# A change to a kernel

A Trainium2 kernel in raw Bass. Each change is traced through the code before it is run; then its result is given, and at the end why.

## The inputs

The reference program's inputs, by name, type and shape:

~~~text
L0_attn_hidden_states: float32 [16, 256, 128]
L0_attn_Wq: float32 [128, 128]
L0_attn_Wk: float32 [128, 128]
L0_attn_Wv: float32 [128, 128]
L0_attn_Wg: float32 [128, 128]
L0_attn_Wo: float32 [128, 128]
L0_attn_sk_w1: float32 [128, 16]
L0_attn_sk_w2: float32 [16, 256]
L0_attn_sk_b2: float32 [256]
L0_attn_sv_w1: float32 [128, 16]
L0_attn_sv_w2: float32 [16, 256]
L0_attn_sv_b2: float32 [256]
L0_attn_gnorm_w: float32 [32]
L0_ffn_router_ln_w: float32 [128]
L0_ffn_router_ln_b: float32 [128]
L0_ffn_router_w: float32 [128, 8]
L0_ffn_router_b: float32 [8]
L0_ffn_exp_ln_w: float32 [8, 128]
L0_ffn_exp_ln_b: float32 [8, 128]
L0_ffn_w1: float32 [8, 128, 512]
L0_ffn_b1: float32 [8, 512]
L0_ffn_w2: float32 [8, 512, 128]
L0_ffn_b2: float32 [8, 128]
L0_ffn_out_ln_w: float32 [128]
L0_ffn_out_ln_b: float32 [128]
L0_c: float32 [16, 128]
L0_wmod: float32 [128, 768]
~~~

## The kernel

This version passes the check below. Parts that the changes do not touch are left out, as marked.

~~~python
import numpy as np
from contextlib import ExitStack
import concourse.bass as bass
from concourse import mybir
F32 = mybir.dt.float32
BF16 = mybir.dt.bfloat16
U32 = mybir.dt.uint32
ACT = mybir.ActivationFunctionType
ALU = mybir.AluOpType
AX = mybir.AxisListType
P = 128
NB = 16
T = 256
D = 128
H = 4
HD = D // H
M = 64
LOW = 16
NE = 8
FF = 512
NC = FF // P
NT = NB * T // P
EPS = 1e-5
CLAMP = 32.0
UNROLL = 4
LAST_LAG = 4
NC2 = 2 * NT
RW = D + 3
REGION = 2 * NB * T
PADROW = NE * REGION
SPARE = P * NC2
BTW = D + NC + 3
WBW = FF + BTW
STEPS = 12
NS = -(-(NC2 + NE - 1) // STEPS) * STEPS
NROUND = NS // STEPS
GROUPS = [(b, b + 1) for b in range(0, NB - 2, 2)] + [(NB - 2,), (NB - 1,)]
def build(nc, inp, out):
    with ExitStack() as ctx:
        def sb(name, shape, dt=F32):
            return ctx.enter_context(nc.sbuf_tensor(name, shape, dt))
        outer = ctx
        def sem(name):
            return outer.enter_context(nc.semaphore(name))
        banks = [ctx.enter_context(nc.psum_tensor(f"bank{i}", [P, 512], F32)) for i in range(8)]
        b3, b4, b5, b6, b7 = banks[3:]
# ... lines 47 to 65 left out
        mod_dram = nc.dram_tensor("mod_dram", [NB, 4 * D], F32, kind="Internal").ap()
        R_LNW, R_LNB, R_RW, R_RB, R_GN, R_C, R_B1 = 0, 8, 16, 17, 18, 32, 48
        NROW = R_B1 + NE * NC
        GA, SB_, CB, GB = 0, 1, 2, 3
# ... lines 70 to 73 left out
        xe_dram = nc.dram_tensor("xe_dram", [PADROW + NE * P, RW], F32, kind="Internal").ap()
        wb_dram = nc.dram_tensor("wb_dram", [(NE + 1) * P, WBW], F32, kind="Internal").ap()
        top, topi = sb("top", [P, NT, 8]), sb("topi", [P, NT, 8], U32)
        xrow = sb("xrow", [P, NT, RW])
        iota_e = sb("iota_e", [P, NE])
        ones_b, upper = sb("ones_b", [P, P], BF16), sb("upper", [P, P], BF16)
        CMAX = 8
        onehot, seen = sb("onehot", [P, 2, NE, 1 + CMAX], BF16), sb("seen", [P, 2, NE, 1 + CMAX], BF16)
        region_base = sb("region_base", [P, NE, CMAX], BF16)
        I32 = mybir.dt.int32
        exp_i, row_i = sb("exp_i", [1, NS], I32), sb("row_i", [1, NS], I32)
        ctx = ExitStack()
        bt_sb = sb("bt_sb", [P, NE, BTW])
        padrow = sb("padrow", [P, 2 * NE, RW])
        keep = sb("keep", [P, NE, 1 + CMAX], BF16)
        ranks = sb("ranks", [P, NE, CMAX])
        padslot, iota_p = sb("padslot", [P, NE], U32), sb("iota_p", [P, 1])
        slot, slot_f = sb("slot", [P, NC2], U32), sb("slot_f", [P, CMAX])
        count_i, ntile, tend, jump = sb("count_i", [1, NE], I32), sb("ntile", [1, NE]), sb("tend", [1, NE]), sb("jump", [1, NE])
        past, exp_f, row_f, ebase = sb("past", [1, NE, NS]), sb("exp_f", [1, NS]), sb("row_f", [1, NS]), sb("ebase", [1, NE])
        iota_j = sb("iota_j", [1, NS])
        mv1 = sb("mv1", [P, 2, 2]); st1 = sb("st1", [P, 2, 6]); ve1 = sb("ve1", [P, 2]); rs1 = sb("rs1", [P, 2])
        mv2 = sb("mv2", [P, 2, 2]); st2 = sb("st2", [P, 2, 6]); ve2 = sb("ve2", [P, 2]); rs2 = sb("rs2", [P, 2])
        mv3 = sb("mv3", [P, 2, 2]); st3 = sb("st3", [P, 2, 6]); ve3 = sb("ve3", [P, 2]); rs3 = sb("rs3", [P, 2])
        xn = sb("xn", [P, 2, 2, D])
        hT = sb("hT", [P, 2, T])
# ... lines 100 to 122 left out
        Wob = sb("Wob", [P, 2, D])
        xn2 = sb("xn2", [P, 2, D]); h2 = sb("h2", [P, 2, D]); h2a = sb("h2a", [P, 2, D])
        xhatT = sb("xhatT", [P, 2, T])
        names = """ld_x0 ld_x ld_qk ld_w ld_c ld_wmod ld_rows ld_ffn ld_b2 set_pool set_dve set_zero low2_ld vec_tp vec_rdy silu_e silu_rdy mod_mm mod_rdy mod_st q_rdy modb_ld0 modb_ld1 modb_ld2 modb_ld3
            wkT_tp out_mm pT_tp s_mm s_mm01 a_mm01 wkexp_rdy wkclip_rdy s_copied01 a_copied01 xT_tp xhatT_tp qk_mm v_mm rlog_mm lg_mm a_mm glt_mm lgtok_tp oT_mm skv_mm ms_mm
            lnz_rdy r0_rdy wk_tok_rdy s_copied hT_rdy xhatT_rdy v_rdy rlog_rdy a_copied lT_rdy eg_rdy sq_rdy wexp_rdy pexp_rdy
            rb_mm rb_rdy  rsln_rdy rs_rdy sigln_rdy sig_rdy
              ve1_rdy xn_rdy px_rdy  rz_rdy x1_rdy   ve2_rdy   h2_rdy   ve3_rdy
            xhat_rdy ropemul_rdy lg2_rdy  lgsub_rdy t1_rdy on_rdy  rsum_rdy clip_rdy z_rdy
            set_route pad_fill pad_st padslot_rdy bt_rdy wb_st oh_rdy rank_mm slot_rdy xs_st tot_mm table_rdy
            rstd1_rdy gate_rdy wob_rdy rstd2_rdy s_masked rope_rdy rstd3_rdy a_masked egc_rdy pnorm_rdy dve_chain""".split()
        S = {n: sem(n) for n in names}
        def need(eng, name, batch):
            if isinstance(batch, int) and not 0 <= batch < NB:
                return
            eng.wait_ge(S[name], batch + 1)
        def need_apart(eng, name, batch):
            eng.wait_ge(S["vec_tp"], 1)
            need(eng, name, batch)
        def live(batch):
            return not isinstance(batch, int) or 0 <= batch < NB
        def pipeline(eng, iteration):
            for i in range(NB + LAST_LAG):
                iteration(i, i % UNROLL)
        def group_ending(batch):
            for g, group in enumerate(GROUPS):
                if group[-1] == batch:
                    return g
            return None
        SENT = {b: group[-1] + 5 + n for group in GROUPS for n, b in enumerate(group)}
        def columns(g):
            return 4 * len(GROUPS[g])
        def group_tiles(g):
            return slice(2 * GROUPS[g][0], 2 * GROUPS[g][-1] + 2)
        def slot_loads(batch, slot):
            if isinstance(batch, int):
                return 16 * (batch // 4 + 1)
            return (batch - slot + 4) * 4
        block = ctx.enter_context(nc.Block())
        @block.sync
        def _(sp):
            xv = inp["x"].rearrange("b (c p) d -> p (b c) d", p=P)
            sp.dma_start(x_sb[:, 0:4, :], xv[:, 0:4, :]).then_inc(S["ld_x0"], 16)
            sp.wait_ge(S["ld_c"], 16)
            for dst, name in ((Wq, "Wq"), (Wk, "Wk")):
                sp.dma_start(dst[:], inp[name]).then_inc(S["ld_qk"], 16)
            for dst, name in ((Wqr, "Wq"), (Wkr, "Wk")):
                dv = dst[:].rearrange("p (h two c) -> p h two c", h=H, two=2)
                sv = inp[name].rearrange("p (h two c) -> p h two c", h=H, two=2)
                for half in range(2):
                    sp.dma_start(dv[:, :, half, :], sv[:, :, 1 - half, :]).then_inc(S["ld_qk"], 16)
            for dst, name in ((Wv, "Wv"), (Wg, "Wg"), (Wo, "Wo"), (cosT, "cosT"), (sinT, "sinT"), (routw, "router_w")):
                sp.dma_start(dst[:], inp[name]).then_inc(S["ld_w"], 16)
            sp.dma_start(low1[:, 0:LOW], inp["sk_w1"]).then_inc(S["ld_w"], 16)
            sp.dma_start(low1[:, LOW:2 * LOW], inp["sv_w1"]).then_inc(S["ld_w"], 16)
            sp.dma_start(rbias[:], inp["router_b"].partition_broadcast(P)).then_inc(S["ld_w"], 16)
            sp.dma_start(x_sb[:, 4:NT, :], xv[:, 4:NT, :]).then_inc(S["ld_x"], 16)
            sp.dma_start(bt_sb[:, :, B2 - FF:B2 - FF + D], inp["b2"].rearrange("e d -> (e d)").partition_broadcast(P).rearrange("p (e d) -> p e d", e=NE)).then_inc(S["ld_b2"], 16)
            sp.dma_start(w2s[:], inp["w2"].rearrange("e (c p) d -> p e c d", p=P)).then_inc(S["ld_ffn"], 16)
            sp.wait_ge(S["mod_rdy"], 2)
            sp.dma_start(mod_dram, mod_rows[:]).then_inc(S["mod_st"], 16)
            sp.wait_ge(S["mod_st"], 16)
            sp.wait_ge(S["ld_b2"], 16)
            sp.wait_ge(S["bt_rdy"], 1)
            wv = wb_dram.rearrange("(e p) w -> p e w", p=P)
            sp.dma_start(wv[:, 0:NE, FF:WBW], bt_sb[:]).then_inc(S["wb_st"], 16)
            sp.dma_start(wv[:, NE, FF:WBW], bt_sb[:, NE - 1, :]).then_inc(S["wb_st"], 16)
            def iteration(i, k):
                if live(i):
                    need(sp, "h2_rdy", i - 4)
                    if isinstance(i, int):
                        src = mod_dram[i, 0:3 * D]
                    else:
                        src = mod_dram[bass.ds(i, 1), 0:3 * D].squeeze(0)
                    sp.dma_start(modb[:, k, :], src.partition_broadcast(P)).then_inc(S[f"modb_ld{k}"], 16)
                if i == 3:
                    sp.dma_start(wb_dram[0:NE * P, 0:FF], inp["w1"].rearrange("e p i -> (e p) i")).then_inc(S["wb_st"], 16)
                    sp.dma_start(wb_dram[NE * P:(NE + 1) * P, 0:FF], inp["w1"][NE - 1]).then_inc(S["wb_st"], 16)
            pipeline(sp, iteration)
            sp.wait_ge(S["wb_st"], 64)
            sp.wait_ge(S["pad_fill"], 16)
            sp.wait_ge(S["xs_st"], 16 * NC2)
        N_QK, N_W = 6, 9
        @block.gpsimd
        def _(pool):
            def gate_step(a, k):
                need(pool, "sig_rdy", a)
                nc.gpsimd.tensor_tensor(gate[:, k, :], g_sb[:, k % 2, :], eg[:, k % 2, :], ALU.mult).then_inc(S["gate_rdy"], 1)
            nc.gpsimd.memset(ident[:], 1.0).then_inc(S["set_pool"], 1)
            nc.gpsimd.memset(headmean[:], 1.0 / HD).then_inc(S["set_pool"], 1)
            nc.gpsimd.memset(halves[:], -0.5).then_inc(S["set_pool"], 1)
            nc.gpsimd.memset(headmask[:], 1.0).then_inc(S["set_pool"], 1)
            pool.wait_ge(S["set_pool"], 4)
            nc.gpsimd.affine_select(out=ident[:], in_=ident[:], compare_op=ALU.is_equal, fill=0.0, base=0,
                                    pattern=[[-1, P]], channel_multiplier=1).then_inc(S["set_pool"], 1)
            for n, hm in enumerate((headmean[:].rearrange("p (h c) -> p h c", h=H), headmask[:])):
                w = hm.shape[2]
                nc.gpsimd.affine_select(out=hm, in_=hm, compare_op=ALU.is_ge, fill=0.0, base=0,
                                        pattern=[[-HD, H], [0, w]], channel_multiplier=1).then_inc(S["set_pool"], 1)
                pool.wait_ge(S["set_pool"], 6 + 2 * n)
                nc.gpsimd.affine_select(out=hm, in_=hm, compare_op=ALU.is_ge, fill=0.0, base=HD - 1,
                                        pattern=[[HD, H], [0, w]], channel_multiplier=-1).then_inc(S["set_pool"], 1)
            small = dict(allow_small_or_imprecise_dtypes=True)
            nc.gpsimd.memset(padrow[:], 0.0)
            nc.gpsimd.memset(upper[:], -1.0)
            nc.gpsimd.memset(ones_b[:], 1.0)
            nc.gpsimd.memset(keep[:], 1.0).then_inc(S["set_route"], 1)
            pool.wait_ge(S["set_route"], 1)
            nc.gpsimd.iota(padrow[:, :, D], pattern=[[2 * P, 2 * NE]], base=SPARE, channel_multiplier=2, **small)
            nc.gpsimd.memset(padrow[:, :, D + 1], -1.0)
            nc.gpsimd.affine_select(out=upper[:], in_=upper[:], compare_op=ALU.is_ge, fill=0.0, base=0,
                                    pattern=[[-1, P]], channel_multiplier=1)
            nc.gpsimd.memset(keep[:, :, 0], 0.0)
            nc.gpsimd.iota(iota_e[:], pattern=[[1, NE]], base=0, channel_multiplier=0, **small)
            nc.gpsimd.iota(bt_sb[:, :, EXPERT - FF], pattern=[[1, NE]], base=0, channel_multiplier=0, **small)
            nc.gpsimd.iota(iota_p[:], pattern=[[0, 1]], base=0, channel_multiplier=1, **small)
            nc.gpsimd.iota(iota_j[:], pattern=[[1, NS]], base=0, channel_multiplier=0, **small)
            nc.gpsimd.iota(ebase[:], pattern=[[REGION, NE]], base=1 - P, channel_multiplier=0, **small)
            nc.gpsimd.memset(onehot[:, 0, :, 0], 0.0)
            nc.gpsimd.iota(region_base[:], pattern=[[REGION // P, NE], [0, CMAX]], base=0, channel_multiplier=0, **small)
            nc.gpsimd.iota(xrow[:, :, D], pattern=[[2, NT]], base=0, channel_multiplier=NC2, **small).then_inc(S["set_route"], 1)
            def scatter(batch, column):
                g = group_ending(batch) if group_ending(batch) is not None else group_ending(batch + 1)
                pool.wait_ge(S["slot_rdy"], g + 1)
                tile = 2 * batch + column // 2
                nc.gpsimd.indirect_dma_start(xe_dram, bass.IndirectOffsetOnAxis(slot[:, 4 * batch + column:4 * batch + column + 1], 0),
                                             xrow[:, tile, :], None).then_inc(S["xs_st"], 16)
            def scatter_some(i, quarter):
                for batch in (i - 5, i - 6):
                    if live(batch) and SENT[batch] == i:
                        scatter(batch, quarter)
            def iteration(i, k):
# ... lines 255 to 261 left out
                if live(c):
                    pool.wait_ge(S[f"modb_ld{kc}"], slot_loads(c, kc))
                    if isinstance(c, int) and c == 0:
                        pool.wait_ge(S["vec_rdy"], 2)
                    need(pool, "out_mm", c - 2)
                    nc.gpsimd.tensor_tensor(Wob[:, kc % 2, :], Wog[:], modb[:, kc, GA * D:(GA + 1) * D],
# ... lines 268 to 297 left out
                if live(b):
                    need(pool, "rsum_rdy", b)
                    for tile in range(2):
                        v = lgs[:, kb % 2, tile, :].rearrange("p (h m) -> p h m", h=H)
# ... lines 302 to 304 left out
            def causal01(buf):
                d = buf[:, 0:2, :].rearrange("p two (h t) -> p (two h) t", h=2)[:, :, 0:P]
                nc.gpsimd.affine_select(out=d, in_=d, compare_op=ALU.is_ge, fill=0.0, base=0, pattern=[[0, H], [1, P]], channel_multiplier=-1)
            def causal2(buf, name):
                d = buf[:, 2, :].rearrange("p (h t) -> p h t", h=H)
                nc.gpsimd.affine_select(out=d, in_=d, compare_op=ALU.is_ge, fill=0.0, base=0, pattern=[[0, H], [1, P]],
                                        channel_multiplier=-1).then_inc(S[name], 1)
            pipeline(pool, iteration)
            for column in range(4):
                scatter(NB - 1, column)
            pool.wait_ge(S["padslot_rdy"], 1)
            for e in range(NE):
                nc.gpsimd.indirect_dma_start(xe_dram, bass.IndirectOffsetOnAxis(padslot[:, e:e + 1], 0), padrow[:, e, :], None).then_inc(S["pad_st"], 16)
        @block.scalar
        def _(act):
            act.wait_ge(S["set_zero"], 1)
            rows = ((R_C, NB, "c"), (R_LNW, NE, "exp_ln_w"), (R_LNB, NE, "exp_ln_b"), (R_B1, NE * NC, "b1"), (R_RW, 1, "router_ln_w"), (R_RB, 1, "router_ln_b"))
            for r, n, name in rows:
                src = inp[name] if n > 1 else inp[name].unsqueeze(0)
                if name == "b1":
                    src = src.rearrange("e (c p) -> (e c) p", p=P)
                act.dma_start(vec_rows[r:r + n, :], src).then_inc(S["ld_c" if name == "c" else "ld_rows"], 16)
            act.dma_start(vec_rows[R_GN:R_GN + 1, :].rearrange("o (h c) -> o h c", h=H),
                          inp["gnorm_w"].unsqueeze(0).unsqueeze(1).broadcast_to([1, H, HD])).then_inc(S["ld_rows"], 16)
# ... lines 329 to 337 left out
            def iteration(i, k):
# ... lines 339 to 344 left out
                if live(e):
                    need(act, "ms_mm", e)
                    need(act, "t1_rdy", e - 1)
                    nc.scalar.activation(rs[:], b6[:, 0:T], ACT.Ln, bias=eps_col).then_inc(S["rsln_rdy"], 1)
                    need(act, "rsln_rdy", e)
                    nc.scalar.activation(rs[:], rs[:], ACT.Exp, scale=-0.5).then_inc(S["rs_rdy"], 1)
# ... lines 351 to 357 left out
                if live(a):
# ... lines 359 to 362 left out
                    nc.scalar.activation(hT[:, k % 2, :], b3[:, 0:T], ACT.Identity, bias=saT[:, bass.ds(a, 1)],
                                         scale=caT[:, bass.ds(a, 1)]).then_inc(S["hT_rdy"], 1)
                if live(d):
                    need(act, "xhatT_tp", d)
# ... lines 367 to 378 left out
                if live(d):
                    need(act, "rlog_mm", d)
                    nc.scalar.copy(rlog[:, bass.ds(d * 2, 2), :], b3[:, T:T + 2 * NE].rearrange("p (c n) -> p c n", c=2)).then_inc(S["rlog_rdy"], 1)
                if live(a):
                    need(act, "glt_mm", a)
# ... lines 384 to 409 left out
                if live(a):
                    need(act, "egc_rdy", a)
                    nc.scalar.activation(eg[:, k % 2, :], eg[:, k % 2, :], ACT.Ln, bias=1.0).then_inc(S["sigln_rdy"], 1)
                    need(act, "sigln_rdy", a)
                    nc.scalar.activation(eg[:, k % 2, :], eg[:, k % 2, :], ACT.Exp, scale=-1.0).then_inc(S["sig_rdy"], 1)
                if i == 0:
                    act.wait_ge(S["set_route"], 2)
                    act.dma_start(xe_dram[PADROW:PADROW + NE * P, :].rearrange("(n p) w -> p n w", p=P), padrow[:, NE:2 * NE, :]).then_inc(S["pad_fill"], 16)
            pipeline(act, iteration)
        @block.vector
        def _(dve):
            chain = [0]
            def link(ins):
                chain[0] += 1
                ins.then_inc(S["dve_chain"], 1)
                dve.wait_ge(S["dve_chain"], chain[0])
            def mark(ins):
                chain[0] += 1
                ins.then_inc(S["dve_chain"], 1)
                return chain[0]
# ... lines 430 to 439 left out
            link(nc.vector.tensor_copy(vecT[:, 0:NROW], b3[:, 0:NROW]))
            nc.vector.tensor_copy(cT[:, 0, :], vecT[:, R_C:R_C + NB]).then_inc(S["vec_rdy"], 1)
            dve.wait_ge(S["silu_e"], 1)
            link(nc.vector.tensor_scalar(cT[:, 1, :], cT[:, 1, :], 1.0, None, ALU.add))
# ... lines 444 to 446 left out
            nc.vector.tensor_copy(saT[:], b3[:, 0:NB])
            nc.vector.tensor_scalar(caT[:], b3[:, NB:2 * NB], 1.0, None, ALU.add).then_inc(S["mod_rdy"], 1)
            def modulation_rows():
                for n, m in ((0, GA), (1, GB)):
# ... lines 451 to 461 left out
            def ln_sums(src2, st):
                for tile in range(2):
                    last = nc.vector.bn_stats(st[:, tile, :], src2[tile])
                return mark(last)
            def ln_moments(st, mv, ve, n):
                for tile in range(2):
                    last = nc.vector.bn_aggr(mv[:, tile, :], st[:, tile, :])
                link(last)
                nc.vector.tensor_scalar(ve[:], mv[:, :, 1], EPS, None, ALU.add).then_inc(S[f"ve{n}_rdy"], 1)
            def ln_stats(src2, st, mv, ve, n):
                sums = ln_sums(src2, st)
                dve.wait_ge(S["dve_chain"], sums)
                ln_moments(st, mv, ve, n)
            def normalize(dst2, src2, mv, r):
                for tile in range(2):
                    last = nc.vector.tensor_scalar(dst2[tile], src2[tile], mv[:, tile, 0:1], r[:, tile:tile + 1],
                                                   ALU.subtract, ALU.mult)
                return last
            def x_tile(b, tile):
                return x_sb[:, bass.ds(b * 2 + tile, 1), :].squeeze(1) if not isinstance(b, int) else x_sb[:, b * 2 + tile, :]
            def choose(g):
                tiles, n, buf, w = group_tiles(g), columns(g) // 2, g % 2, columns(g)
                dve.wait_ge(S["rlog_rdy"], GROUPS[g][-1] + 1)
                if g == 0:
                    dve.wait_ge(S["rb_rdy"], 1)
                    dve.wait_ge(S["set_route"], 2)
                link(nc.vector.tensor_tensor(rlog[:, tiles, :], rlog[:, tiles, :], rbias[:].unsqueeze(1).broadcast_to([P, n, NE]), ALU.add))
                for j in range(tiles.start, tiles.stop):
# ... lines 490 to 494 left out
                if g >= 2:
                    dve.wait_ge(S["rank_mm"], g - 1)
                if g >= 1:
                    nc.vector.tensor_copy(onehot[:, buf, :, 0], seen[:, 1 - buf, :, columns(g - 1)])
# ... lines 499 to 502 left out
                if w == CMAX:
                    scanned = [t[:].rearrange("p e c -> p (e c)") if t is keep else t[:, buf].rearrange("p e c -> p (e c)") for t in (seen, keep, onehot)]
                    nc.vector.tensor_tensor_scan(scanned[0], scanned[1], scanned[2], 0.0, ALU.mult, ALU.add).then_inc(S["oh_rdy"], 1)
                else:
                    link(nc.vector.tensor_copy(seen[:, buf, :, 0], onehot[:, buf, :, 0]))
                    for c in range(1, 1 + w):
                        last = nc.vector.tensor_tensor(seen[:, buf, :, c], seen[:, buf, :, c - 1], onehot[:, buf, :, c], ALU.add)
                        if c < w:
                            link(last)
                    last.then_inc(S["oh_rdy"], 1)
            def place(g):
                buf, w = g % 2, columns(g)
                dve.wait_ge(S["rank_mm"], g + 1)
                link(nc.vector.tensor_tensor(ranks[:, :, 0:w], b7[:, T:T + NE * w].rearrange("p (e c) -> p e c", e=NE), onehot[:, buf, :, 1:1 + w], ALU.mult))
                c0 = 4 * GROUPS[g][0]
                nc.vector.tensor_reduce(slot_f[:, 0:w], ranks[:, :, 0:w].rearrange("p e c -> p c e"), AX.X, ALU.add).then_inc(S["dve_chain"], 1)
                chain[0] += 1
                dve.wait_ge(S["dve_chain"], chain[0])
                nc.vector.tensor_copy(slot[:, c0:c0 + w], slot_f[:, 0:w]).then_inc(S["slot_rdy"], 1)
            def iteration(i, k):
                a, b, c, e = i, i - 1, i - 2, i - 3
# ... lines 524 to 548 left out
                if live(a):
# ... lines 550 to 552 left out
                    if isinstance(a, int) and a == 0:
                        modulation_rows()
                        dve.wait_ge(S["ld_w"], 16 * N_W)
                        nc.vector.tensor_scalar(Wog[:], Wo[:], vecT[:, R_GN:R_GN + 1], None, ALU.mult)
                        nc.vector.tensor_scalar(routwg[:], routw[:], vecT[:, R_RW:R_RW + 1], None, ALU.mult).then_inc(S["vec_rdy"], 1)
                        dve.wait_ge(S["rb_mm"], 1)
                        nc.vector.tensor_tensor(rbias[:], b6[:, 0:NE], rbias[:], ALU.add).then_inc(S["rb_rdy"], 1)
                        dve.wait_ge(S["set_route"], 2)
                        nc.vector.tensor_copy(bt_sb[:, :, 0:NC], vecT[:, R_B1:R_B1 + NE * NC].rearrange("p (e c) -> p e c", c=NC))
                        nc.vector.tensor_copy(bt_sb[:, :, LNW - FF], vecT[:, R_LNW:R_LNW + NE])
                        nc.vector.tensor_copy(bt_sb[:, :, LNB - FF], vecT[:, R_LNB:R_LNB + NE]).then_inc(S["bt_rdy"], 1)
                if live(b):
                    need(dve, "r0_rdy", b)
# ... lines 566 to 635 left out
                if live(b):
                    dve.wait_ge(S["dve_chain"], sums)
                    nc.vector.reciprocal(rsum[:], mx[:]).then_inc(S["rsum_rdy"], 1)
                if group_ending(i - 4) is not None:
                    choose(group_ending(i - 4))
            pipeline(dve, iteration)
            place(len(GROUPS) - 1)
            tt, ts = nc.vector.tensor_tensor, nc.vector.tensor_scalar
            dve.wait_ge(S["tot_mm"], 1)
            ts(padslot[:], b6[:, 0:NE], iota_p[:], None, ALU.add).then_inc(S["padslot_rdy"], 1)
            link(tt(count_i[:], b6[0:1, 0:NE], ebase[:], ALU.subtract))
            link(ts(count_i[:], count_i[:], 7, None, ALU.logical_shift_right))
            link(ts(ntile[:], count_i[:], 1.0, None, ALU.max))
            link(nc.vector.tensor_tensor_scan(tend[:], ones[0:1, 0:NE], ntile[:], 0.0, ALU.mult, ALU.add))
            link(ts(jump[:], ntile[:], -1.0, float(REGION // P), ALU.mult, ALU.add))
            link(tt(past[:], iota_j[:].unsqueeze(1).broadcast_to([1, NE, NS]), tend[:].unsqueeze(2).broadcast_to([1, NE, NS]), ALU.is_ge))
            link(nc.vector.tensor_reduce(exp_f[:], past[:].rearrange("p e s -> p s e"), AX.X, ALU.add))
            link(tt(past[:], past[:], jump[:].unsqueeze(2).broadcast_to([1, NE, NS]), ALU.mult))
            nc.vector.tensor_scalar(exp_i[:], exp_f[:], float(NE - 1), None, ALU.min)
            link(nc.vector.tensor_reduce(row_f[:], past[:].rearrange("p e s -> p s e"), AX.X, ALU.add))
            link(tt(row_f[:], row_f[:], iota_j[:], ALU.add))
            ts(row_i[:], row_f[:], float(P), None, ALU.mult).then_inc(S["table_rdy"], 1)
        @block.tensor
        def _(pe):
            mm, tp = nc.tensor.matmul, nc.tensor.transpose
            pe.wait_ge(S["set_pool"], 9)
            pe.wait_ge(S["set_route"], 2)
            pe.wait_ge(S["ld_c"], 16)
            pe.wait_ge(S["ld_rows"], 16 * 6)
# ... lines 665 to 668 left out
            mm(b3[:, NB:2 * NB], wmod[:, D:2 * D], cT[:, 3, :], start=True, stop=True)
            mm(b7[0:NB, :], cT[:, 3, :], wmod[:, 2 * D:6 * D], start=True, stop=True).then_inc(S["mod_mm"], 1)
            pe.wait_ge(S["ld_qk"], 16 * N_QK)
            pe.wait_ge(S["set_dve"], 1)
            pe.wait_ge(S["mod_rdy"], 1)
            def rank(g):
                buf, w = g % 2, columns(g)
                o = b7[:, T:T + NE * w].rearrange("p (e c) -> p e c", e=NE)
                pe.wait_ge(S["oh_rdy"], g + 1)
                mm(o, ones_b[:], seen[:, buf, :, 1:1 + w], start=True, stop=False)
                mm(o, ones_b[:], region_base[:, :, 0:w], start=False, stop=False)
                mm(o, upper[:], onehot[:, buf, :, 1:1 + w], start=False, stop=True).then_inc(S["rank_mm"], 1)
            def iteration(i, k):
                a, b, c, e, d = i, i - 1, i - 2, i - 3, i - 4
# ... lines 683 to 697 left out
                if live(e):
                    need(pe, "sq_rdy", e)
                    need(pe, "lgsub_rdy", c)
                    need(pe, "px_rdy", e)
                    mm(b6[:, 0:T], headmean[:], sq[:], start=True, stop=True).then_inc(S["ms_mm"], 1)
                if live(b):
                    need(pe, "rope_rdy", b)
# ... lines 705 to 724 left out
                if live(e):
                    need(pe, "on_rdy", e)
                    need(pe, "wob_rdy", e)
                    if group_ending(i - 5) is not None:
                        pe.wait_ge(S["slot_rdy"], group_ending(i - 5) + 1)
                    for tile in range(2):
                        last = mm(b7[:, tile * D:(tile + 1) * D], onT[:, ke % 2, tile * P:(tile + 1) * P], Wob[:, ke % 2, :],
# ... lines 732 to 755 left out
                if live(a):
                    if isinstance(a, int) and a == 0:
                        pe.wait_ge(S["ld_w"], 16 * N_W)
                        pe.wait_ge(S["low2_ld"], 64)
                        mm(b6[:, 0:NE], vecT[:, R_RB:R_RB + 1].broadcast_to([P, P]), routw[:], start=True, stop=True).then_inc(S["rb_mm"], 1)
                    need(pe, "xhatT_rdy", d)
                    for tile in range(2):
# ... lines 763 to 807 left out
                if live(c):
# ... lines 809 to 811 left out
                    for ch in range(2):
                        for h in range(H):
                            r = A_sb[:, h // 2, (h % 2) * T:(h % 2 + 1) * T] if ch == 0 else A_sb[:, 2, h * P:(h + 1) * P]
                            last = mm(b7[h * HD:(h + 1) * HD, ch * P:T], v_tok[:, kc, ch, h * HD:(h + 1) * HD], r,
                                      start=ch == 0, stop=ch == 1)
# ... lines 817 to 820 left out
            pipeline(pe, iteration)
            pe.wait_ge(S["slot_rdy"], len(GROUPS) - 1)
            rank(len(GROUPS) - 1)
            g = len(GROUPS) - 1
            mm(b6[:, 0:NE], ones_b[:], seen[:, g % 2, :, columns(g)], start=True, stop=False)
            mm(b6[:, 0:NE], ones_b[:], region_base[:, :, 0], start=False, stop=True).then_inc(S["tot_mm"], 1)
        ctx.close()
        ctx = outer
        LAG_T, LAG_U, LAG_D, LAG_S = 3, 4, 5, 7
        RING = dict(gath=4, wb=6, scat=6)
        PAIR = NB // (NROUND - 1)
        GROUP = 4
        NG = NT // GROUP
        olw, olb = sb("olw", [P, D]), sb("olb", [P, D])
        gbb = sb("gbb", [P, NB, D])
        outw = sb("outw", [P, NB, D])
        pw = sb("pw", [P, NT, 4])
        idxr = sb("idxr", [P, RING["scat"]], U32)
        xg = sb("xg", [P, RING["gath"], RW])
        wbg = sb("wbg", [P, RING["wb"], WBW])
# ... lines 841 to 845 left out
        ROWS = SPARE + 4 * NE * P
        y_dram = nc.dram_tensor("y_dram", [ROWS, D], F32, kind="Internal").ap()
# ... lines 848 to 860 left out
        up_bank, down_bank, tile_bank = banks[0:2], banks[2:4], banks[4:6]
        def need_tile(eng, name, n, k):
            if isinstance(n, int) and not 0 <= n * STEPS + k < NS:
                return
            eng.wait_ge(S[name], n * STEPS + k + 1)
        def need_ring(eng, name, n, k):
            if isinstance(n, int) and not 0 <= n * STEPS + k < NS:
                return
            ring = RING[name]
            eng.wait_ge(S[f"{name}{k % ring}"], (n * (STEPS // ring) + k // ring + 1) * 16)
        def has_tile(n, k):
            return not isinstance(n, int) or 0 <= n * STEPS + k < NS
        def tiles(eng, step):
            for k in range(STEPS):
                step(0, k)
            with eng.Fori(1, NROUND) as n:
                for k in range(STEPS):
                    step(n, k)
            for k in range(LAG_S + 1):
                step(NROUND, k)
        def at(table, n, k):
            j = n * STEPS + k
            return table[0:1, j:j + 1] if isinstance(n, int) else table[0:1, bass.ds(j, 1)]
        @block.sync
        def _(sp):
            sp.wait_ge(S["table_rdy"], 1)
            def step(j):
                row = sp.value_load(row_i[0:1, j:j + 1], min_val=0, max_val=PADROW + NE * P - P)
                e = row // REGION
                if j < NE:
                    sp.wait_ge(S["pad_st"], 16 * (j + 1))
                need_tile(sp, "tile_tp", 0, j - RING["gath"])
                need_tile(sp, "idxr_rdy", 0, j - RING["gath"])
                sp.dma_start(xg[:, j % RING["gath"], :], xe_dram[bass.ds(row, P), :]).then_inc(S[f"gath{j % RING['gath']}"], 16)
                need_tile(sp, "y_rdy", 0, j - RING["wb"])
                sp.dma_start(wbg[:, j % RING["wb"], :], wb_dram[bass.ds(e * P, P), :]).then_inc(S[f"wb{j % RING['wb']}"], 16)
                if j == STEPS - 1:
                    sp.dma_start(olw[:], inp["out_ln_w"].partition_broadcast(P)).then_inc(S["f_ld"], 16)
                    sp.dma_start(olb[:], inp["out_ln_b"].partition_broadcast(P)).then_inc(S["f_ld"], 16)
                    sp.dma_start(gbb[:], mod_dram[:, GB * D:(GB + 1) * D].partition_broadcast(P)).then_inc(S["f_ld"], 16)
            for j in range(NS):
                step(j)
            for r in range(RING["scat"]):
                sp.wait_ge(S[f"scat{r}"], 16 * (NS // RING["scat"]))
            yv = y_dram[0:P * NC2, :].rearrange("(p g c) d -> p g (c d)", p=P, g=NG)
            ov = out.rearrange("b (c p) d -> p (b c) d", p=P)
            def load(g, r):
                sp.dma_start(yk[:, r, :, :, :].rearrange("p t k d -> p (t k d)"), yv[:, g, :]).then_inc(S[f"yk_ld{r}"], 16)
            for g in range(NG):
                if g >= 3:
                    sp.wait_ge(S["acc_rdy"], g - 2)
                load(g, g % 3)
            for g in range(NG):
                sp.wait_ge(S["out_rdy"], g + 1)
                sp.dma_start(ov[:, g * GROUP:(g + 1) * GROUP, :], x_sb[:, g * GROUP:(g + 1) * GROUP, :]).then_inc(S["out_st"], 16)
            sp.wait_ge(S["out_st"], 16 * NG)
        @block.gpsimd
        def _(pool):
            nc.gpsimd.memset(halves4[:], -0.5).then_inc(S["f_halves"], 1)
            pool.wait_ge(S["f_halves"], 1)
            def step(n, k):
                kk = (k - LAG_S) % STEPS
                if has_tile(n, k - LAG_S):
                    need_tile(pool, "idxr_rdy", n, k - LAG_S)
                    need_tile(pool, "y_rdy", n, k - LAG_S)
                    nc.gpsimd.indirect_dma_start(y_dram, bass.IndirectOffsetOnAxis(idxr[:, kk % RING["scat"]:kk % RING["scat"] + 1], 0),
                                                 y[:, kk % RING["scat"], :], None).then_inc(S[f"scat{kk % RING['scat']}"], 16)
            for j in range(NS + LAG_S):
                step(j // STEPS, j % STEPS)
            for g in range(NG + 2):
                if g < NG:
                    pool.wait_ge(S["ve4_rdy"], g + 1)
                    if g >= 2:
                        pool.wait_ge(S["yn_rdy"], g - 1)
                    nc.gpsimd.tensor_tensor(rs4[:, g % 2, :], ve4[:], halves4[:], ALU.pow).then_inc(S["rs4_rdy"], 1)
                if g >= 2:
                    pool.wait_ge(S["f_fin"], NROUND)
                    pool.wait_ge(S["yo_rdy"], g - 1)
                    xg_ = x_sb[:, (g - 2) * GROUP:(g - 1) * GROUP, :]
                    nc.gpsimd.tensor_tensor(xg_, xg_, yo[:, g % 2], ALU.add).then_inc(S["out_rdy"], 1)
        @block.scalar
        def _(act):
            act.wait_ge(S["f_s0"], 1)
            nc.scalar.activation(pw[:, :, 1], pw[:, :, 0], ACT.Exp).then_inc(S["f_s"], 1)
            act.wait_ge(S["f_s"], 1)
            nc.scalar.activation(gelu_out[:], pw[:, 0, 1:2], ACT.Gelu)
            def step(n, k):
                if has_tile(n, k - LAG_U):
                    kk = (k - LAG_U) % STEPS
                    r = (k - LAG_U) % 2
                    need_ring(act, "wb", n, k - LAG_U)
                    need_tile(act, "down_mm", n, k - LAG_U - 2)
                    need_tile(act, "up_mm", n, k - LAG_U)
                    for j in range(NC):
                        last = nc.scalar.activation(hid[:, r, j, :], up_bank[r][:, j * P:(j + 1) * P], ACT.Gelu, bias=wbg[:, kk % RING["wb"], B1 + j:B1 + j + 1])
                    last.then_inc(S["hid_rdy"], 1)
            tiles(act, step)
            def first_choice(g):
                act.wait_ge(S[f"yk_ld{g % 3}"], 16 * (g // 3 + 1))
                if g >= 2:
                    act.wait_ge(S["acc_rdy"], g - 1)
                for t in range(GROUP):
                    last = nc.scalar.activation(y0[:, g % 2, t, :], yk[:, g % 3, t, 0, :], ACT.Copy, scale=pw[:, g * GROUP + t, 2:3])
                last.then_inc(S["y0_rdy"], 1)
            first_choice(0)
            first_choice(1)
            for g in range(NG):
                if g + 2 < NG:
                    first_choice(g + 2)
                act.wait_ge(S["nmr_rdy"], g + 1)
                if g >= 1:
                    act.wait_ge(S["yo_rdy"], g)
                for t in range(GROUP):
                    last = nc.scalar.activation(yn[:, t, :], acc[:, g % 2, t, :], ACT.Identity, scale=rs4[:, g % 2, t:t + 1], bias=nmr[:, g % 2, t:t + 1])
                last.then_inc(S["yn_rdy"], 1)
        @block.vector
        def _(dve):
            n_ops = [0]
            def link(ins):
                n_ops[0] += 1
                ins.then_inc(S["f_ops"], 1)
                dve.wait_ge(S["f_ops"], n_ops[0])
# ... lines 983 to 989 left out
            dve.wait_ge(S["ld_ffn"], 16)
            dve.wait_ge(S["table_rdy"], 1)
            def step(n, k):
                if has_tile(n, k - LAG_T):
                    kk = (k - LAG_T) % STEPS
                    g, r, s = kk % RING["gath"], kk % RING["wb"], kk % RING["scat"]
                    need_ring(dve, "scat", n, k - LAG_T - RING["scat"])
                    need_ring(dve, "wb", n, k - LAG_T)
                    need_ring(dve, "gath", n, k - LAG_T)
                    nc.vector.scalar_tensor_tensor(out=idxr[:, s:s + 1], in0=xg[:, g, D + 1:D + 2], scalar=wbg[:, r, EXPERT:EXPERT + 1],
                                                   in1=xg[:, g, D:D + 1], op0=ALU.not_equal, op1=ALU.add).then_inc(S["idxr_rdy"], 1)
                    need_tile(dve, "up_mm", n, k - LAG_T - 2)
                    need_tile(dve, "tile_tp", n, k - LAG_T)
                    ts(xgT[:, kk % 2, :], tile_bank[kk % 2][:, 0:P], wbg[:, r, LNW:LNW + 1], wbg[:, r, LNB:LNB + 1], ALU.mult, ALU.add).then_inc(S["xgT_rdy"], 1)
                    e = dve.value_load(at(exp_i, n, k - LAG_T), min_val=0, max_val=NE - 1)
                    need_tile(dve, "down_mm", n, k - LAG_T - 2)
                    nc.vector.tensor_copy(w2c[:, kk % 2], w2s[:, bass.ds(e, 1), :, :].squeeze(1)).then_inc(S["w2c_rdy"], 1)
                if has_tile(n, k - LAG_D):
                    kk = (k - LAG_D) % STEPS
                    need_ring(dve, "scat", n, k - LAG_D - RING["scat"])
                    need_tile(dve, "down_mm", n, k - LAG_D)
                    tt(y[:, kk % RING["scat"], :], down_bank[kk % 2][:, 0:D], wbg[:, kk % RING["wb"], B2:B2 + D], ALU.add).then_inc(S["y_rdy"], 1)
            def output_factors(n, b0, w):
                gv = gbb[:, bass.ds(b0, w), :]
                tt(outw[:, bass.ds(b0, w), :], gv, olw[:].unsqueeze(1).broadcast_to([P, w, D]), ALU.mult)
                tt(gv, gv, olb[:].unsqueeze(1).broadcast_to([P, w, D]), ALU.mult).then_inc(S["outb_rdy"], 1)
                dve.wait_ge(S["outb_rdy"], n)
                xv = x_sb[:, bass.ds(b0 * 2, 2 * w), :].rearrange("p (b c) d -> p b c d", c=2)
                tt(xv, xv, gv.unsqueeze(2).broadcast_to([P, w, 2, D]), ALU.add).then_inc(S["f_fin"], 1)
            for k in range(STEPS):
                step(0, k)
            dve.wait_ge(S["f_ld"], 48)
            with dve.Fori(1, NROUND) as n:
                for k in range(STEPS):
                    step(n, k)
                    if k == STEPS // 2:
                        output_factors(n, (n - 1) * PAIR, PAIR)
            for k in range(LAG_S + 1):
                step(NROUND, k)
                if k == 0:
                    output_factors(NROUND, (NROUND - 1) * PAIR, NB - (NROUND - 1) * PAIR)
            for g in range(NG + 1):
                if g < NG:
                    dve.wait_ge(S["y0_rdy"], g + 1)
                    if g >= 2:
                        dve.wait_ge(S["yn_rdy"], g - 1)
                    for t in range(GROUP):
                        last = nc.vector.scalar_tensor_tensor(out=acc[:, g % 2, t, :], in0=yk[:, g % 3, t, 1, :], scalar=pw[:, g * GROUP + t, 3:4],
                                                              in1=y0[:, g % 2, t, :], op0=ALU.mult, op1=ALU.add)
                    last.then_inc(S["acc_rdy"], 1)
# ... lines 1040 to 1048 left out
                if g < NG:
# ... lines 1050 to 1053 left out
                    dve.wait_ge(S["mv4_rdy"], g + 1)
                    ts(ve4[:], mv4[:, g % 2, :, 1], EPS, None, ALU.add).then_inc(S["ve4_rdy"], 1)
                if g >= 1:
                    dve.wait_ge(S["yn_rdy"], g)
# ... lines 1058 to 1063 left out
        def _(pe):
            mm = nc.tensor.matmul
            def step(n, k):
                if has_tile(n, k - LAG_T):
                    kk = k - LAG_T
                    need_tile(pe, "xgT_rdy", n, kk - 2)
                    need_ring(pe, "gath", n, kk)
                    nc.tensor.transpose(tile_bank[kk % 2][:, 0:P], xg[:, kk % RING["gath"], 0:D], ident[:]).then_inc(S["tile_tp"], 1)
                if has_tile(n, k - LAG_U):
                    kk = k - LAG_U
                    need_tile(pe, "hid_rdy", n, kk - 2)
                    need_ring(pe, "wb", n, kk)
                    need_tile(pe, "xgT_rdy", n, kk)
                    for j in range(NC):
                        last = mm(up_bank[kk % 2][:, j * P:(j + 1) * P], wbg[:, kk % RING["wb"], j * P:(j + 1) * P], xgT[:, kk % 2, :], start=True, stop=True)
                    last.then_inc(S["up_mm"], 1)
                if has_tile(n, k - LAG_D):
                    kk = k - LAG_D
                    need_tile(pe, "y_rdy", n, kk - 2)
                    need_tile(pe, "hid_rdy", n, kk)
                    need_tile(pe, "w2c_rdy", n, kk)
                    for j in range(NC):
                        last = mm(down_bank[kk % 2][:, 0:D], hid[:, kk % 2, j, :], w2c[:, kk % 2, j, :], start=j == 0, stop=j == NC - 1)
                    last.then_inc(S["down_mm"], 1)
            tiles(pe, step)
_INS = dict(x="L0_attn_hidden_states", Wq="L0_attn_Wq", Wk="L0_attn_Wk", Wv="L0_attn_Wv", Wg="L0_attn_Wg", Wo="L0_attn_Wo",
# ... lines 1090 to 1094 left out
def rope_tables():
    half = HD // 2
    inv_freq = (1.0 / 10000.0 ** (np.arange(half, dtype=np.float32) / half)).astype(np.float32)
    ang = np.arange(T, dtype=np.float32)[None, :] * inv_freq[:, None]
    cos, sin = np.cos(ang), np.sin(ang)
    return (np.ascontiguousarray(np.tile(np.concatenate([cos, cos]), (H, 1))),
            np.ascontiguousarray(np.tile(np.concatenate([-sin, sin]), (H, 1))))
def kernel(**inputs):
    import concourse.bacc as bacc
    from concourse.bass_utils import run_bass_kernel_spmd
    nc = bacc.Bacc("TRN2", target_bir_lowering=False, num_devices=1)
    arrays = {n: np.ascontiguousarray(inputs[full]) for n, full in _INS.items()}
    arrays["cosT"], arrays["sinT"] = rope_tables()
    aps = {n: nc.dram_tensor(f"in_{n}", a.shape, F32, kind="ExternalInput").ap() for n, a in arrays.items()}
    out = nc.dram_tensor("out", [NB, T, D], F32, kind="ExternalOutput").ap()
    build(nc, aps, out)
    r = run_bass_kernel_spmd(nc, [{f"in_{n}": a for n, a in arrays.items()}], core_ids=[0])
    return r.results[0]["out"]
~~~

## The check

Each version is built for the chip and then run in the instruction-level simulator with its race detector on. The run must end, and the outputs must be finite and agree with the reference within bounds. A version can fail by a data race, a semaphore race, a deadlock, NaN or inf, wrong values, a read of memory that it has not written, or a refusal by the build. The simulator fills memory that was never written with NaN and refuses most reads of bytes that still belong to an earlier tile.

## Change 1, to the kernel above

~~~diff
--- before.py
+++ after.py
@@ -87,7 +87,7 @@
         padrow = sb("padrow", [P, 2 * NE, RW])
         keep = sb("keep", [P, NE, 1 + CMAX], BF16)
         ranks = sb("ranks", [P, NE, CMAX])
-        padslot, iota_p = sb("padslot", [P, NE], U32), sb("iota_p", [P, 1])
+        endrow = sb("endrow", [1, NE], I32)
         slot, slot_f = sb("slot", [P, NC2], U32), sb("slot_f", [P, CMAX])
         count_i, ntile, tend, jump = sb("count_i", [1, NE], I32), sb("ntile", [1, NE]), sb("tend", [1, NE]), sb("jump", [1, NE])
         past, exp_f, row_f, ebase = sb("past", [1, NE, NS]), sb("exp_f", [1, NS]), sb("row_f", [1, NS]), sb("ebase", [1, NE])
@@ -129,7 +129,7 @@
             rb_mm rb_rdy  rsln_rdy rs_rdy sigln_rdy sig_rdy
               ve1_rdy xn_rdy px_rdy  rz_rdy x1_rdy   ve2_rdy   h2_rdy   ve3_rdy
             xhat_rdy ropemul_rdy lg2_rdy  lgsub_rdy t1_rdy on_rdy  rsum_rdy clip_rdy z_rdy
-            set_route pad_fill pad_st padslot_rdy bt_rdy wb_st oh_rdy rank_mm slot_rdy xs_st tot_mm table_rdy
+            set_route pad_fill pad_st endrow_rdy bt_rdy wb_st oh_rdy rank_mm slot_rdy xs_st tot_mm table_rdy
             rstd1_rdy gate_rdy wob_rdy rstd2_rdy s_masked rope_rdy rstd3_rdy a_masked egc_rdy pnorm_rdy dve_chain""".split()
         S = {n: sem(n) for n in names}
         def need(eng, name, batch):
@@ -149,7 +149,7 @@
                 if group[-1] == batch:
                     return g
             return None
-        SENT = {b: group[-1] + 5 + n for group in GROUPS for n, b in enumerate(group)}
+        SENT = {b: group[-1] + 5 + (n if group[-1] < NB - 3 else 0) for group in GROUPS for n, b in enumerate(group)}
         def columns(g):
             return 4 * len(GROUPS[g])
         def group_tiles(g):
@@ -158,6 +158,11 @@
             if isinstance(batch, int):
                 return 16 * (batch // 4 + 1)
             return (batch - slot + 4) * 4
+        def put_pad(eng, e):
+            if e < 2:
+                eng.wait_ge(S["endrow_rdy"], 1)
+            row = eng.value_load(endrow[0:1, e:e + 1], min_val=0, max_val=PADROW)
+            eng.dma_start(xe_dram[bass.ds(row, P), :], padrow[:, e, :]).then_inc(S["pad_st"], 16)
         block = ctx.enter_context(nc.Block())
         @block.sync
         def _(sp):
@@ -200,6 +205,8 @@
                     sp.dma_start(wb_dram[NE * P:(NE + 1) * P, 0:FF], inp["w1"][NE - 1]).then_inc(S["wb_st"], 16)
             pipeline(sp, iteration)
             sp.wait_ge(S["wb_st"], 64)
+            for e in range(0, NE, 2):
+                put_pad(sp, e)
             sp.wait_ge(S["pad_fill"], 16)
             sp.wait_ge(S["xs_st"], 16 * NC2)
         N_QK, N_W = 6, 9
@@ -235,7 +242,6 @@
             nc.gpsimd.memset(keep[:, :, 0], 0.0)
             nc.gpsimd.iota(iota_e[:], pattern=[[1, NE]], base=0, channel_multiplier=0, **small)
             nc.gpsimd.iota(bt_sb[:, :, EXPERT - FF], pattern=[[1, NE]], base=0, channel_multiplier=0, **small)
-            nc.gpsimd.iota(iota_p[:], pattern=[[0, 1]], base=0, channel_multiplier=1, **small)
             nc.gpsimd.iota(iota_j[:], pattern=[[1, NS]], base=0, channel_multiplier=0, **small)
             nc.gpsimd.iota(ebase[:], pattern=[[REGION, NE]], base=1 - P, channel_multiplier=0, **small)
             nc.gpsimd.memset(onehot[:, 0, :, 0], 0.0)
@@ -312,9 +318,6 @@
             pipeline(pool, iteration)
             for column in range(4):
                 scatter(NB - 1, column)
-            pool.wait_ge(S["padslot_rdy"], 1)
-            for e in range(NE):
-                nc.gpsimd.indirect_dma_start(xe_dram, bass.IndirectOffsetOnAxis(padslot[:, e:e + 1], 0), padrow[:, e, :], None).then_inc(S["pad_st"], 16)
         @block.scalar
         def _(act):
             act.wait_ge(S["set_zero"], 1)
@@ -416,6 +419,8 @@
                     act.wait_ge(S["set_route"], 2)
                     act.dma_start(xe_dram[PADROW:PADROW + NE * P, :].rearrange("(n p) w -> p n w", p=P), padrow[:, NE:2 * NE, :]).then_inc(S["pad_fill"], 16)
             pipeline(act, iteration)
+            for e in range(1, NE, 2):
+                put_pad(act, e)
         @block.vector
         def _(dve):
             chain = [0]
@@ -642,7 +647,7 @@
             place(len(GROUPS) - 1)
             tt, ts = nc.vector.tensor_tensor, nc.vector.tensor_scalar
             dve.wait_ge(S["tot_mm"], 1)
-            ts(padslot[:], b6[:, 0:NE], iota_p[:], None, ALU.add).then_inc(S["padslot_rdy"], 1)
+            nc.vector.tensor_copy(endrow[:], b6[0:1, 0:NE]).then_inc(S["endrow_rdy"], 1)
             link(tt(count_i[:], b6[0:1, 0:NE], ebase[:], ALU.subtract))
             link(ts(count_i[:], count_i[:], 7, None, ALU.logical_shift_right))
             link(ts(ntile[:], count_i[:], 1.0, None, ALU.max))
@@ -828,7 +833,8 @@
         ctx = outer
         LAG_T, LAG_U, LAG_D, LAG_S = 3, 4, 5, 7
         RING = dict(gath=4, wb=6, scat=6)
-        PAIR = NB // (NROUND - 1)
+        FACTORS = range(NS - 32, NS, 8)
+        PAIR = NB // len(FACTORS)
         GROUP = 4
         NG = NT // GROUP
         olw, olb = sb("olw", [P, D]), sb("olb", [P, D])
@@ -871,13 +877,8 @@
         def has_tile(n, k):
             return not isinstance(n, int) or 0 <= n * STEPS + k < NS
         def tiles(eng, step):
-            for k in range(STEPS):
-                step(0, k)
-            with eng.Fori(1, NROUND) as n:
-                for k in range(STEPS):
-                    step(n, k)
-            for k in range(LAG_S + 1):
-                step(NROUND, k)
+            for j in range(NS + LAG_S + 1):
+                step(j // STEPS, j % STEPS)
         def at(table, n, k):
             j = n * STEPS + k
             return table[0:1, j:j + 1] if isinstance(n, int) else table[0:1, bass.ds(j, 1)]
@@ -887,14 +888,14 @@
             def step(j):
                 row = sp.value_load(row_i[0:1, j:j + 1], min_val=0, max_val=PADROW + NE * P - P)
                 e = row // REGION
-                if j < NE:
-                    sp.wait_ge(S["pad_st"], 16 * (j + 1))
+                if j == 0:
+                    sp.wait_ge(S["pad_st"], 16 * NE)
                 need_tile(sp, "tile_tp", 0, j - RING["gath"])
                 need_tile(sp, "idxr_rdy", 0, j - RING["gath"])
                 sp.dma_start(xg[:, j % RING["gath"], :], xe_dram[bass.ds(row, P), :]).then_inc(S[f"gath{j % RING['gath']}"], 16)
                 need_tile(sp, "y_rdy", 0, j - RING["wb"])
                 sp.dma_start(wbg[:, j % RING["wb"], :], wb_dram[bass.ds(e * P, P), :]).then_inc(S[f"wb{j % RING['wb']}"], 16)
-                if j == STEPS - 1:
+                if j == 2 * STEPS:
                     sp.dma_start(olw[:], inp["out_ln_w"].partition_broadcast(P)).then_inc(S["f_ld"], 16)
                     sp.dma_start(olb[:], inp["out_ln_b"].partition_broadcast(P)).then_inc(S["f_ld"], 16)
                     sp.dma_start(gbb[:], mod_dram[:, GB * D:(GB + 1) * D].partition_broadcast(P)).then_inc(S["f_ld"], 16)
@@ -934,7 +935,7 @@
                         pool.wait_ge(S["yn_rdy"], g - 1)
                     nc.gpsimd.tensor_tensor(rs4[:, g % 2, :], ve4[:], halves4[:], ALU.pow).then_inc(S["rs4_rdy"], 1)
                 if g >= 2:
-                    pool.wait_ge(S["f_fin"], NROUND)
+                    pool.wait_ge(S["f_fin"], len(FACTORS))
                     pool.wait_ge(S["yo_rdy"], g - 1)
                     xg_ = x_sb[:, (g - 2) * GROUP:(g - 1) * GROUP, :]
                     nc.gpsimd.tensor_tensor(xg_, xg_, yo[:, g % 2], ALU.add).then_inc(S["out_rdy"], 1)
@@ -1016,18 +1017,13 @@
                 dve.wait_ge(S["outb_rdy"], n)
                 xv = x_sb[:, bass.ds(b0 * 2, 2 * w), :].rearrange("p (b c) d -> p b c d", c=2)
                 tt(xv, xv, gv.unsqueeze(2).broadcast_to([P, w, 2, D]), ALU.add).then_inc(S["f_fin"], 1)
-            for k in range(STEPS):
-                step(0, k)
-            dve.wait_ge(S["f_ld"], 48)
-            with dve.Fori(1, NROUND) as n:
-                for k in range(STEPS):
-                    step(n, k)
-                    if k == STEPS // 2:
-                        output_factors(n, (n - 1) * PAIR, PAIR)
-            for k in range(LAG_S + 1):
-                step(NROUND, k)
-                if k == 0:
-                    output_factors(NROUND, (NROUND - 1) * PAIR, NB - (NROUND - 1) * PAIR)
+            for j in range(NS + LAG_S + 1):
+                step(j // STEPS, j % STEPS)
+                if j in FACTORS:
+                    if j == FACTORS[0]:
+                        dve.wait_ge(S["f_ld"], 48)
+                    n = FACTORS.index(j)
+                    output_factors(n + 1, n * PAIR, PAIR)
             for g in range(NG + 1):
                 if g < NG:
                     dve.wait_ge(S["y0_rdy"], g + 1)
~~~

### Trace

1. The hunks in order.
 - `padslot` [128,8] U32 and `iota_p` go; `endrow` [1,8] I32 comes.
 - Semaphore `padslot_rdy` becomes `endrow_rdy`.
 - `SENT` changes for the group whose last batch is 13.
 - `put_pad` is new: register load of `endrow`, plain DMA of `padrow[:, e, :]` into `xe_dram`, `pad_st` +16.
 - SP calls it for even e and ACT for odd e; Pool loses its eight indirect pad scatters and the `iota_p` iota.
 - DVE writes `endrow` from `b6` row 0.
 - `FACTORS` and `PAIR` change; `tiles` and the DVE loop are unrolled.
 - SP waits `pad_st` once, at 16*NE; the `f_ld` loads move to j = 24; Pool waits `f_fin` at 4.

2. `SENT`. `GROUPS` is (0,1) ... (12,13), (14,), (15,).
 - Group (0,1) keeps 6 and 7. Group (12,13) has last 13, which is not below 13, so both batches get 18 (before: 18 and 19). Batch 14 gets 19 and batch 15 gets 20.
 - `scatter_some(18, q)` tests batches 13 and 12, and both match. At i = 19 it tests 14 and 13, and only 14 matches. The pipeline ends at i = 19 and the tail sends 15.
 - That is 16*4 = 64 scatters, so `xs_st` reaches 16*64, which SP awaits.
 - Could batch 13 be sent before its row is ready? `scatter` waits `slot_rdy` at 7, as batch 12 did at the same i. Batch 14 already goes out at batch + 5 under its own group's wait, so 13 now has the same lag. The `xrow` feature writes are left out. No new wait at i = 18 appears, so no new cycle does either.

3. Do the pad rows keep their meaning?
 - `b6` holds `ones_b` times the last `seen` column, plus `ones_b` times `region_base`: count_e + 128*(64e) = count_e + 8192e, equal on every partition.
 - Formerly row p went to that value plus p. Now `xe_dram[bass.ds(row, P), :]` takes `padrow[:, e, :]` with partition p at row + p, which is the same placement.
 - The stated maximum PADROW = 65536 plus 128 fits in 65536 + 1024 rows.
 - `tensor_copy(endrow[:], b6[0:1, 0:NE])` has PSUM fp32 as input and SBUF int32 as output, legal on DVE, and the values are exact in fp32.

4. Who writes before who reads?
 - SP's first call is e = 0 and ACT's first is e = 1; both satisfy `if e < 2` and wait `endrow_rdy` at 1. Later calls follow in program order on the same sequencer.
 - The copy runs after `tot_mm`, so `b6` is ready.
 - `padrow` is filled by Pool before `set_route` reaches 2. ACT waits for that at i = 0. SP gets it through `endrow_rdy`, because `choose` on DVE waits `set_route` 2 first. The increment sits on the last of Pool's instructions, and each core works through its share in order.

5. Can the pad DMAs collide in DRAM with Pool's last scatters, which nothing orders against them?
 - The rank sum is the total through column c minus the tokens at or after this partition, so slots for e run from 8192e to 8192e + count - 1. The pad starts at 8192e + count.
 - A token can pick an expert once, so count is at most 4096 and the pad ends well before 8192(e+1). `pad_fill` starts at 65536.
 - The byte sets are disjoint. A detector that took an indirect write as the whole tensor could object. No printed wait orders ACT's `pad_fill` against the scatters in the passing version, so exact rows are what the printed lines suggest.

6. `pad_st` has two issuing queues now. Queue order would not support partial counts: the Trainium skill says DMA completion is not FIFO and only the full increment shows that data landed. The old `16 * (j + 1)` waits are replaced by 16*8 = 128, the sum of every increment (4*16 from SP and 4*16 from ACT). No subset can meet it, so the count is unambiguous.

7. Could second-block buffers overwrite `padrow` while pad DMAs still read it? No wait in the first block covers `pad_st`.
 - After the inner stack opens, `bt_sb` takes 8*135*4 = 4320 bytes and `padrow` 16*131*4 = 8384, so `padrow` covers bytes 4320 to 12704.
 - The second block allocates `olw` 0–512, `olb` 512–1024, `gbb` 1024–9216 and `outw` 9216–17408. Only `gbb` and `outw` overlie it.
 - `gbb` is loaded by SP at j = 24, after the 128 wait at j = 0. `outw` is written by DVE after `f_ld` 48, which follows that load. `xg`, `halves4`, `pw` and `w2c` lie beyond.
 - `endrow` is read only by sequencer loads that finish inside the block; `slot` is covered by `xs_st`.

8. The removed Pool tail took a wait on `padslot_rdy` with it. Does anything printed rely on Pool having passed it? The second block's Pool waits are on its own semaphores, and `xe_dram` gathers come only from SP, which waits `pad_fill`, `xs_st` and `pad_st`. Nothing is left uncovered.

9. Unrolling. NC2 + NE - 1 = 71, so NS = 72 and NROUND = 6.
 - j runs 0..79. The old form ran round 0, rounds 1–5, then eight steps of round 6, also ending at 79.
 - Middle trip j = 12: n = 1, k = 0, tile 9 for LAG_T. `need_ring` for `gath` uses slot -3 % 4 = 1 and value (3 - 1 + 1)*16 = 48; tile 9 is the third load of slot 1.
 - Last: j = 79 with LAG_S gives tile 72, and `has_tile` is false; tile 71 went out to scatter at j = 78, inside Pool's own unchanged range. `at` takes its integer slice.

10. `FACTORS` is 40, 48, 56, 64, so PAIR = 4 and the spans are batches 0–3, 4–7, 8–11, 12–15, covering all 16. `outb_rdy` is awaited at 1, 2, 3, 4, each matching its own increment. `f_fin` ends at 4, as Pool expects. AP ranks match the old calls.

11. Does DVE's `f_ld` wait at j = 40 stall SP? SP reaches j = 24 once `y_rdy` covers tile 18, which DVE does at j = 23. That is before 40, so the loads are issued and no cycle closes.

12. Weighing: no certain fault was found. The riskiest new access is the pad DMA from SP and ACT into `xe_dram` beside Pool's unordered scatters, closed by the disjoint rows from `endrow` and the `pad_st` wait at `16 * NE`. Next is `padrow` under `gbb`, closed by the same wait. The left-out parts of `choose` and `iteration` were not judged. The forecast is a pass.

Verdict before the run: it passes the check (chance of passing: 85 in 100).

### Result

The version passed the check. It also gave the right result on a Trainium2 chip.

## Why change 1 passed

A near version read memory that it had not written, or went out of bounds:

~~~text
RuntimeError: Attempt to read data for sbuf tensor outw (id: 114) accessed memory that's potentially conflicting with
  - past (line 41, 
~~~

From that version to this one:

~~~diff
--- before.py
+++ after.py
@@ -834,5 +834,5 @@
         LAG_T, LAG_U, LAG_D, LAG_S = 3, 4, 5, 7
         RING = dict(gath=4, wb=6, scat=6)
-        FACTORS = range(4 * STEPS - 8, NS - 8, 4)
+        FACTORS = range(NS - 32, NS, 8)
         PAIR = NB // len(FACTORS)
         GROUP = 4
~~~

Unrolling the loop let `output_factors` be called from one fixed place. The old code made an extra call for the remainder, `NB - (NROUND - 1) * PAIR`; the new code has none. So `len(FACTORS) * PAIR` must itself equal NB = 16. With NS = 72, `FACTORS = range(NS - 32, NS, 8)` is 40, 48, 56, 64: four calls. `PAIR = NB // len(FACTORS)` is then 4, and the spans 0–3, 4–7, 8–11 and 12–15 fill all of `outw`.

The near version's `range(4 * STEPS - 8, NS - 8, 4)` is 40, 44, 48, 52, 56, 60. Six calls make `PAIR` 16 // 6 = 2, so only batches 0–11 are written. Pool's `f_fin` wait follows `len(FACTORS)` and is met all the same, so no semaphore notices the gap.

The message names a read of `outw` over bytes of `past`. With sizes added unpadded, `outw` batch 12 starts at byte 15360 from the start of the freed area, and `past` spans 13552–15856. Unwritten batch 12 therefore lies partly on `past`, likely the read refused; the reading lines are left out.

The rule is the check's own: most reads of bytes still holding another tensor's data are refused. That the division must be exact comes from the code.

The trace in hindsight. Step 10 decided it: it listed 40, 48, 56, 64, took `PAIR` as 4 and found the spans "covering all 16", which is what the near version breaks. It did not say that the remainder call had gone, and step 12 ranked other accesses as riskier. The clean run settles, for the simulator, step 5's doubt that a detector might object to writes into `xe_dram` with nothing ordering them; the chip's right result is a separate run. Step 2 left the `xrow` feature writes open because their lines are left out, and step 12 left `choose` and `iteration` unjudged; the pass reports no fault there.

To carry over. When a loop is rescheduled and its remainder call is removed, multiply the number of calls by the span of each and compare with the full extent, because a completion count derived from the same number of calls will be met even when part of the buffer is unwritten.
